# A change to a kernel

A Trainium2 kernel in raw Bass. Each change is traced through the code before it is run; then its result is given, and at the end why.

## The inputs

From the reference program:

~~~python
kernel_name = 'mk_dlrm_tower_d1_rec_r8_0ac960'
~~~

The reference program's inputs, by name, type and shape:

~~~text
dense_ctx: float32 [512, 16]
ids: int32 [512, 39]
tbl_0: float32 [125000, 16]
tbl_1: float32 [1250, 16]
tbl_2: float32 [12500, 16]
tbl_3: float32 [1000, 16]
tbl_4: float32 [1250, 16]
tbl_5: float32 [1250, 16]
tbl_6: float32 [1000, 16]
tbl_7: float32 [1000, 16]
tbl_8: float32 [12500, 16]
tbl_9: float32 [1000, 16]
tbl_10: float32 [12500, 16]
tbl_11: float32 [12500, 16]
tbl_12: float32 [125000, 16]
tbl_13: float32 [12500, 16]
tbl_14: float32 [1250, 16]
tbl_15: float32 [125000, 16]
tbl_16: float32 [12500, 16]
tbl_17: float32 [1000, 16]
tbl_18: float32 [12500, 16]
tbl_19: float32 [125000, 16]
tbl_20: float32 [1000, 16]
tbl_21: float32 [12500, 16]
tbl_22: float32 [12500, 16]
tbl_23: float32 [1250, 16]
tbl_24: float32 [125000, 16]
tbl_25: float32 [12500, 16]
tbl_26: float32 [1000, 16]
tbl_27: float32 [1000, 16]
tbl_28: float32 [12500, 16]
tbl_29: float32 [1250, 16]
tbl_30: float32 [1250, 16]
tbl_31: float32 [125000, 16]
tbl_32: float32 [1000, 16]
tbl_33: float32 [125000, 16]
tbl_34: float32 [12500, 16]
tbl_35: float32 [125000, 16]
tbl_36: float32 [1250, 16]
tbl_37: float32 [1000, 16]
tbl_38: float32 [125000, 16]
W_top1: float32 [272, 512]
b_top1: float32 [512]
W_top2: float32 [512, 256]
b_top2: float32 [256]
W_top3: float32 [256, 1]
L0_rec_w0: float32 [39, 39, 128]
L0_rec_w1: float32 [39, 64, 128]
L0_rec_w2: float32 [39, 64, 128]
L0_rec_b0: float32 [128]
L0_rec_b1: float32 [128]
L0_rec_b2: float32 [128]
~~~

## The kernel

This version passes the check below. Parts that the changes do not touch are left out, as marked.

~~~python
import concourse.bass as bass
from concourse import mybir
from contextlib import ExitStack
BATCH, FIELDS, DIM = 512, 39, 16
PART = 128
OUT = 128
KEEP = OUT // 2
SUB = 32
N = DIM * SUB
CHUNKS = BATCH // SUB
BY = PART // SUB
GATHERS = -(-FIELDS // BY)
ROT = FIELDS // 2 + 1
ROT_PER_TILE = PART // FIELDS
T0 = -(-ROT // ROT_PER_TILE)
TURN = FIELDS + 1
ROWS0 = ROT_PER_TILE * TURN
LAST0 = (ROT - (T0 - 1) * ROT_PER_TILE) * TURN
T1 = -(-FIELDS // 2)
SKEW = 11
LAST = T1 - 1
TIMES = 5
LINES = TIMES * FIELDS
GT = 2
G0 = -(-T0 // GT)
G1 = T1 // GT
GROUPS = {0: G0, 1: G1, 2: G1}
KIND = {0: "vwww", 1: "vgwwvgwwvw", 2: "gvwgvwwvww"}
TAKEN = {0: (1, 0, 2, 3), 1: (2, 0, 1, 3, 6, 4, 5, 7, 9, 8), 2: (2, 1, 0, 5, 4, 3, 6, 8, 7, 9)}
WHOLE_SLOTS = 4
RAW_SLOTS = 2
PART_SLOTS = {"v": 2, "g": 2}
LAG = 2
SECTION = 4
EARLY = 3
SECTIONS = T1 // SECTION
STORES = 2 * BY
FOLDS = 3
FIRST_ROWS, FIRST_KEPT = 11, 2
H1, H2, DENSE = 512, 256, 16
DENSE_AT = (0, 32, 64)
DENSE_ROWS = DENSE_AT[-1] + DENSE
def tiles_of(layer, g):
    return range(GT * g, min(T0 if layer == 0 else T1 - 1, GT * g + GT))
def groups_of(layer, kind):
    return [g for g in range(GROUPS[layer]) if KIND[layer][g] in kind]
def whole_tiles(layer):
    return [t for g in groups_of(layer, "w") for t in tiles_of(layer, g)]
def split_tiles(layer):
    return [t for g in groups_of(layer, "vg") for t in tiles_of(layer, g)]
def tower(nc, A, fields, out):
    fp32, fp32r, i32 = mybir.dt.float32, mybir.dt.float32r, mybir.dt.int32
    ALU, ACT = mybir.AluOpType, mybir.ActivationFunctionType
    RELU = ACT.Relu
    with ExitStack() as ctx:
        def sb(name, shape, dt=fp32):
            return ctx.enter_context(nc.sbuf_tensor(name, shape, dt))
        def bank(name):
            return ctx.enter_context(nc.psum_tensor(name, [PART, N], fp32))
        def sem(name):
            return ctx.enter_context(nc.semaphore(name))
        W = {n: len(whole_tiles(n)) for n in range(3)}
        P0, P1, P2 = (len(split_tiles(n)) for n in range(3))
        PARTS = P0 + P1 + P2 + 2
# ... lines 65 to 68 left out
        bias = sb("bias", [PART, 3])
# ... lines 70 to 79 left out
        bc = [sb(f"bc{n}", [PART, T1, N]) for n in range(2)]
        whole = sb("whole", [PART, WHOLE_SLOTS, GT, N])
        raw = sb("raw", [PART, RAW_SLOTS, GT, N])
        high = {k: sb(f"high_{k}", [PART, PART_SLOTS[k], GT, N], fp32r) for k in "vg"}
        low = {k: sb(f"low_{k}", [PART, PART_SLOTS[k], GT, N], fp32r) for k in "vg"}
        stack_raw = sb("stack_raw", [PART, N])
        stack = sb("stack", [PART, N], fp32r)
        direct = [sb("direct01", [PART, N]), sb("direct2", [PART, N])]
        halves = [sb(f"sum{n}", [PART, n * SUB]) for n in (8, 4, 2)]
        logits = sb("logits", [PART, 2, BATCH])
        dense = logits[:, :, :].rearrange("p a b -> p (a b)")[:, 0:BATCH // PART * DENSE_ROWS].rearrange("p (j r) -> p j r", r=DENSE_ROWS)
        dense_parts = sb("dense_parts", [DENSE_ROWS, BATCH], fp32r)
        rows = bc[1][:, :, :].rearrange("p a n -> p (a n)").rearrange("p (t s) -> p t s", s=OUT)
        to_split = rows[:, 0:PARTS, :]
# ... lines 94 to 102 left out
        xk = [bank(f"xk{n}") for n in range(2)]
        left = bank("left")
        raw_bank = ctx.enter_context(nc.psum_tensor("raw_bank", [PART, GT, N], fp32))
# ... lines 106 to 121 left out
        gathered = [sem(f"gathered{n}") for n in range(2)]
# ... lines 123 to 129 left out
        bc_in = [[sem(f"bc_in{b}_{n}") for n in range(SECTIONS)] for b in range(2)]
        whole_ready = sem("whole_ready")
        whole_free = sem("whole_free")
        raw_ready = {k: sem(f"raw_ready_{k}") for k in "vg"}
        high_ready = {k: sem(f"high_ready_{k}") for k in "vg"}
        low_ready = {k: sem(f"low_ready_{k}") for k in "vg"}
        parts_free = {k: sem(f"parts_free_{k}") for k in "vg"}
        stack_ready = sem("stack_ready")
        stack_high = sem("stack_high")
        stack_low = sem("stack_low")
        stack_free = sem("stack_free")
        x_ready = [sem(f"x_ready{n}") for n in range(2)]
        d_ready = [sem(f"d_ready{n}") for n in range(3)]
        d_free = [sem(f"d_free{n}") for n in range(3)]
        folded = sem("folded")
        dense_zero = sem("dense_zero")
        dense_in = sem("dense_in")
        dense_t = sem("dense_t")
        dense_high = sem("dense_high")
        top_high = sem("top_high")
# ... lines 150 to 159 left out
        CHUNK_ROWS = LINES * N
        ROWS = (ROWS0, PART, PART)
        PHASES = range(1, CHUNKS)
        IN = range(CHUNKS)
        STEPS = [(0, 0), (1, 0), (0, 1), (2, 0), (0, 2), (1, 1)]
        STEPS += [(layer, p + 2 - layer) for p in PHASES for layer in range(3) if p + 2 - layer in IN]
        EACH = [(layer, c, g) for layer, c in STEPS for g in range(GROUPS[layer])]
        NO = {k: {x: n for n, x in enumerate(x for x in EACH if KIND[x[0]][x[2]] == k)} for k in "wvg"}
        WHOLE_NO = NO["w"]
        STACK_NO = {x: n for n, x in enumerate(x for x in STEPS if x[0])}
        FOLDED = [(0, 0), (1, 0), (0, 1), (0, 2), (1, 1)]
        FOLDED += [x for p in range(1, CHUNKS + 1) for x in ((2, p - 1), (0, p + 2), (1, p + 1)) if x[1] in IN]
        FOLD_NO = {x: n for n, x in enumerate(FOLDED)}
        PART_AT = {(layer, t): n for n, (layer, t) in enumerate((m, t) for m in range(3) for t in split_tiles(m))}
        WHOLE_AT = {(m, t): n for m in range(3) for n, t in enumerate(whole_tiles(m))}
        def wholes_to(layer, c):
            return max(WHOLE_NO[layer, c, h] for h in groups_of(layer, "w")) + 1
        def multiplied(engine, layer, c, g):
            for kind, ready in (("w", whole_ready), ("v", raw_ready["v"]), ("g", raw_ready["g"])):
                done = [NO[kind][layer, c, h] for h in groups_of(layer, kind) if h <= g]
                if done:
                    engine.wait_ge(ready, max(done) + 1)
        def turn_bank(c):
            return z[1] if c == 3 else z[2]
        def layer0_read(engine, c):
            multiplied(engine, 0, c, G0 - 1)
        def store_rows(queue, c, part):
            at, turns, again = c * CHUNK_ROWS, GATHERS * N, FIELDS * N
            first, width = (0, PART) if part == 0 else (PART // DIM, (GATHERS - PART // DIM) * DIM)
            for f in range(BY):
                if part and f == BY - 1:
                    width = (FIELDS - f * GATHERS - first) * DIM
                queue.dma_start(bass.AP(fields.tensor, at + f * turns + first * N, [[SUB, width], [again, TIMES], [1, SUB]]),
                                xt[0:width, part, None, f * SUB:(f + 1) * SUB].to_broadcast([width, TIMES, SUB])).then_inc(stored, 16)
        @block.sync
        def _(sp):
# ... lines 196 to 202 left out
            def store(c):
                sp.wait_ge(xt_ready, 2 * (c + 1))
                store_rows(sp, c, 0)
                if c:
                    store_rows(sp, c, 1)
                sp.wait_ge(stored, (c + 1) * 16 * STORES)
            def load_rotations(c):
# ... lines 210 to 214 left out
                for r in range(ROT_PER_TILE):
                    src = bass.AP(fields.tensor, at, [[N, TURN], [1, N]])
                    sp.dma_start(rep[r * TURN:(r + 1) * TURN, :], src).then_inc(rep_in, 16)
                if c > 1:
                    layer0_read(sp, c - 1)
# ... lines 220 to 222 left out
            def load_broadcasts(c, sections=range(SECTIONS)):
# ... lines 224 to 236 left out
                if c >= 2:
                    sp.wait_ge(stack_ready, STACK_NO[2, c - 2] + 1)
                for half in range(2):
                    src = bass.AP(fields.tensor, at + (SKEW * LAST % FIELDS) * N, [[N, KEEP], [1, N]])
                    sp.dma_start(bc[b][half * KEEP:(half + 1) * KEEP, LAST, :], src).then_inc(bc_in[b][SECTIONS - 1], 16)
            store(0)
            load_rotations(0)
# ... lines 244 to 255 left out
            multiplied(sp, 2, CHUNKS - 2, G1 - 1)
            sp.wait_ge(stack_ready, STACK_NO[2, CHUNKS - 2] + 1)
            sp.dma_start(wt1[:, :, :], A["W_top1"][0:2 * OUT, :].rearrange("(t p) n -> p t n", p=PART)).then_inc(top_in, 16)
            for row in DENSE_AT:
                sp.dma_start(wt1_dense[row:row + DENSE, :, :], A["W_top1"][2 * OUT:2 * OUT + DENSE, :].rearrange("p (a s) -> p a s", s=OUT)).then_inc(top_in, 16)
            sp.dma_start(wt2[:, :, :], A["W_top2"].rearrange("(t p) n -> p t n", p=PART)).then_inc(top_in, 16)
            sp.wait_ge(y_ready, 1)
# ... lines 263 to 265 left out
        def _(pool):
            pool.memset(dense[:, :, :], 0.0).then_inc(dense_zero, 1)
            pool.memset(ident[:, :], 0.0).then_inc(ident_zero, 1)
            pool.wait_ge(ident_zero, 1)
            pool.affine_select(out=ident[:, :], in_=ident[:, :], compare_op=ALU.not_equal, fill=1.0,
                               base=0, pattern=[[-1, PART]], channel_multiplier=1).then_inc(ident_ready, 1)
            pool.wait_ge(ids_in, 32)
            pool.tensor_tensor(rows_all[:, :, :], ids_all[:, :, :], base[:, None, :].to_broadcast([PART, CHUNKS, GATHERS]), ALU.add).then_inc(rows_ready, 1)
            pool.wait_ge(rows_ready, 1)
            def gather(c, columns=range(GATHERS)):
                if c >= 2:
                    pool.wait_ge(transposed, c - 1)
                for j in columns:
                    pool.indirect_dma_start(emb[c % 2][:, j * DIM:(j + 1) * DIM], None, A["tables"],
                                            bass.IndirectOffsetOnAxis(rows_all[:, c, j:j + 1], 0)).then_inc(gathered[c % 2], 16)
            def landed(c):
                pool.wait_ge(gathered[c % 2], (c // 2 + 1) * 16 * GATHERS)
            def landed_early(c):
                pool.wait_ge(gathered[c % 2], (c // 2 * GATHERS + EARLY) * 16)
            issued = {"folds": 0, "stacks": 0, "lows": 0}
            def own_done():
                if issued["folds"]:
                    pool.wait_ge(folded, FOLDS * issued["folds"])
                if issued["stacks"]:
                    pool.wait_ge(stack_low, issued["stacks"])
                if issued["lows"]:
                    pool.wait_ge(low_ready["g"], issued["lows"])
            def stack_part(layer, c):
                own_done()
                pool.wait_ge(stack_high, STACK_NO[layer, c] + 1)
                pool.tensor_tensor(stack[KEEP:PART, :], stack_raw[KEEP:PART, :], stack[KEEP:PART, :], ALU.subtract).then_inc(stack_low, 1)
                issued["stacks"] += 1
            def low_part(layer, c, i):
                k, m = NO["g"][layer, c, groups_of(layer, "g")[i]], ROWS[layer]
                own_done()
                issued["lows"] += 1
                pool.wait_ge(high_ready["g"], k + 1)
                pool.tensor_tensor(low["g"][0:m, k % PART_SLOTS["g"]], raw[0:m, k % RAW_SLOTS], high["g"][0:m, k % PART_SLOTS["g"]], ALU.subtract).then_inc(low_ready["g"], 1)
            def low_parts(layer, c):
                for i in range(len(groups_of(layer, "g"))):
                    low_part(layer, c, i)
            def fold(layer, c):
                n = FOLDS * FOLD_NO[layer, c]
                part = (slice(0, KEEP), slice(KEEP, PART), slice(0, PART))[layer]
                column = layer // 2
                src, width = direct[column], N // 2
                own_done()
                pool.wait_ge(d_ready[layer], c + 1)
                pool.tensor_tensor(halves[0][part, :], src[part, 0:width], src[part, width:2 * width], ALU.add).then_inc(d_free[layer], 1)
                pool.wait_ge(d_free[layer], c + 1)
                pool.tensor_tensor(halves[1][part, :], halves[0][part, 0:width // 2], halves[0][part, width // 2:width], ALU.add).then_inc(folded, 1)
                pool.wait_ge(folded, n + 1)
                pool.tensor_tensor(halves[2][part, :], halves[1][part, 0:width // 4], halves[1][part, width // 4:width // 2], ALU.add).then_inc(folded, 1)
                pool.wait_ge(folded, n + 2)
                pool.tensor_tensor(logits[part, column, c * SUB:(c + 1) * SUB], halves[2][part, 0:SUB], halves[2][part, SUB:2 * SUB], ALU.add).then_inc(folded, 1)
                issued["folds"] += 1
            for c in range(3):
                gather(c)
            landed(1)
            landed(2)
            fold(0, 0)
            low_parts(1, 0)
            stack_part(1, 0)
            own_done()
            gather(3)
            landed(3)
            fold(1, 0)
            low_parts(2, 0)
            fold(0, 1)
            stack_part(2, 0)
            own_done()
            gather(4, range(EARLY))
            landed_early(4)
            low_parts(1, 1)
            stack_part(1, 1)
            own_done()
            gather(4, range(EARLY, GATHERS))
            landed(4)
            fold(0, 2)
            fold(1, 1)
            for p in range(1, CHUNKS + 1):
                if p + 4 in IN:
                    own_done()
                    gather(p + 4, range(EARLY))
                    landed_early(p + 4)
                fold(2, p - 1)
                if p + 1 in IN:
                    low_parts(1, p + 1)
                if p + 4 in IN:
                    own_done()
                    gather(p + 4, range(EARLY, GATHERS))
                    landed(p + 4)
                if p + 1 in IN:
                    stack_part(1, p + 1)
                if p in IN:
                    low_parts(2, p)
                if p + 2 in IN:
                    fold(0, p + 2)
                if p + 1 in IN:
                    fold(1, p + 1)
                if p in IN:
                    stack_part(2, p)
        @block.scalar
        def _(act):
            act.dma_start(base[:, :], A["base"]).then_inc(ids_in, 16)
            for layer in range(3):
                act.dma_start(bias[:, layer:layer + 1], A[f"L0_rec_b{layer}"].rearrange("(s a) -> s a", a=1)).then_inc(small_in, 16)
            act.wait_ge(dense_zero, 1)
            for row in DENSE_AT:
# ... lines 375 to 379 left out
            def turned(c):
                act.wait_ge(transposed, c + 1)
                if c:
                    act.wait_ge(stored, c * 16 * STORES)
                rest = GATHERS * DIM - PART
                turn = turn_bank(c)
                act.activation(xt[:, 0, :], turn[:, 0:PART], ACT.Copy).then_inc(xt_ready, 1)
                act.activation(xt[0:rest, 1, :], turn[0:rest, PART:2 * PART], ACT.Copy).then_inc(xt_ready, 1)
            def left_factor(c):
                act.wait_ge(rep_in, (c + 1) * 16 * ROT_PER_TILE)
                layer0_read(act, c - 1)
                act.activation(left0, rep[:, :], ACT.Copy).then_inc(left_ready, 1)
            def high_parts(layer, c, first=0, end=GATHERS):
                for g in groups_of(layer, "vg")[first:end]:
                    kind = KIND[layer][g]
                    k, m, slots = NO[kind][layer, c, g], ROWS[layer], PART_SLOTS[kind]
                    src = raw_bank[0:m] if kind == "v" else raw[0:m, k % RAW_SLOTS]
                    act.wait_ge(raw_ready[kind], k + 1)
                    if k >= slots:
                        act.wait_ge(parts_free[kind], k + 1 - slots)
                    act.activation(high[kind][0:m, k % slots], src, ACT.Copy).then_inc(high_ready[kind], 1)
            def stack_part(layer, c):
                n = STACK_NO[layer, c]
                act.wait_ge(stack_ready, n + 1)
                if n:
                    act.wait_ge(stack_free, n)
                act.activation(stack[:, :], stack_raw[:, :], ACT.Copy).then_inc(stack_high, 1)
            def kept(layer):
                for half in range(2):
                    act.activation(xk[layer][half * KEEP:(half + 1) * KEEP, :], z[layer][0:KEEP, :], RELU, bias=bias[0:KEEP, layer:layer + 1]).then_inc(x_ready[layer], 1)
            def layer0_out(c):
                act.wait_ge(whole_free, wholes_to(0, c))
                if c:
                    act.wait_ge(d_free[0], c)
                else:
                    kept(0)
                act.activation(direct[0][0:KEEP, :], z[0][KEEP:OUT, :], RELU, bias=bias[KEEP:OUT, 0:1]).then_inc(d_ready[0], 1)
                if c:
                    act.wait_ge(stack_ready, STACK_NO[1, c - 1] + 1)
                    kept(0)
            def layer1_direct(c):
                act.wait_ge(stack_free, STACK_NO[1, c] + 1)
                if c:
                    act.wait_ge(d_free[1], c)
                act.activation(direct[0][KEEP:OUT, :], z[1][KEEP:OUT, :], RELU, bias=bias[KEEP:OUT, 1:2]).then_inc(d_ready[1], 1)
            def layer1_kept(c):
                if c:
                    act.wait_ge(stack_ready, STACK_NO[2, c - 1] + 1)
                kept(1)
            def layer2_out(c):
                act.wait_ge(stack_free, STACK_NO[2, c] + 1)
                if c:
                    act.wait_ge(d_free[2], c)
                act.activation(direct[1][:, :], z[2][:, :], RELU, bias=bias[:, 2:3]).then_inc(d_ready[2], 1)
            act.wait_ge(small_in, 48)
            act.wait_ge(dense_t, 1)
            act.activation(dense_parts[:, :], dense_bank[0:DENSE_ROWS, :], ACT.Copy).then_inc(dense_high, 1)
            act.wait_ge(w0_ready, 2)
            act.activation(w_high[0:ROWS0, 0:P0, :], to_split[0:ROWS0, 0:P0, :], ACT.Copy).then_inc(w_high_ready, 1)
            act.wait_ge(split_in, 16)
# ... lines 440 to 464 left out
            for p in range(1, CHUNKS + 1):
# ... lines 466 to 470 left out
                if p == CHUNKS:
                    act.wait_ge(top_in, 80)
                    act.wait_ge(stack_free, STACK_NO[1, CHUNKS - 1] + 1)
                    act.activation(wt1_parts, wt1_dense, ACT.Copy).then_inc(top_high, 1)
                layer2_out(p - 1)
                if p + 1 in IN:
                    high_parts(1, p + 1, 0, 2)
                if p + 3 in IN:
                    turned(p + 3)
                if p + 1 in IN:
                    high_parts(1, p + 1, 2)
                    stack_part(1, p + 1)
                if p in IN:
                    high_parts(2, p, 0, 2)
                if p + 2 in IN:
                    layer0_out(p + 2)
                if p in IN:
                    high_parts(2, p, 2, 3)
                if p + 1 in IN:
                    layer1_direct(p + 1)
                if p in IN:
                    high_parts(2, p, 3)
                if p + 3 in IN:
                    left_factor(p + 3)
                if p in IN:
                    stack_part(2, p)
                if p + 1 in IN:
                    layer1_kept(p + 1)
            act.wait_ge(small_top_in, 48)
            act.wait_ge(whole_free, len(WHOLE_NO))
            for m in range(H1 // PART):
                act.wait_ge(h1_done, m + 1)
                act.activation(h1[:, m, :], h1_banks[m], RELU, bias=bt1[:, m:m + 1]).then_inc(h1_ready, 1)
            for m in range(H2 // PART):
                act.wait_ge(h2_done, m + 1)
                act.activation(h2[:, m, :], z[1 + m][:, :], RELU, bias=bt2[:, m:m + 1]).then_inc(h2_ready, 1)
            act.wait_ge(y_done, 1)
            act.activation(y, xk[0][0:1, :], ACT.Copy).then_inc(y_ready, 1)
        @block.vector
        def _(dve):
            dve.wait_ge(w0_in, 48)
            nc.vector.tensor_tensor(w[0][0:ROWS0, :, :], w[0][0:ROWS0, :, :], w0_rev[0:ROWS0, 0:W[0], :], ALU.add).then_inc(w0_ready, 1)
            nc.vector.tensor_tensor(to_split[0:ROWS0, 0:P0, :], to_split[0:ROWS0, 0:P0, :], w0_rev[0:ROWS0, W[0]:T0, :], ALU.add).then_inc(w0_ready, 1)
            dve.wait_ge(w_high_ready, 1)
            dve.wait_ge(w0_ready, 2)
            nc.vector.tensor_tensor(w_low[0:ROWS0, 0:P0, :], to_split[0:ROWS0, 0:P0, :], w_high[0:ROWS0, 0:P0, :], ALU.subtract).then_inc(w_low_ready, 1)
            dve.wait_ge(split_in, 16)
            dve.wait_ge(w_high_ready, 2)
            nc.vector.tensor_tensor(w_low[:, P0:PARTS, :], to_split[:, P0:PARTS, :], w_high[:, P0:PARTS, :], ALU.subtract).then_inc(w_low_ready, 1)
            lower = slice(DENSE_AT[1], DENSE_AT[1] + DENSE)
            dve.wait_ge(dense_high, 1)
            nc.vector.tensor_tensor(dense_parts[lower, :], dense_bank[lower, :], dense_parts[lower, :], ALU.subtract).then_inc(dense_ready, 1)
            pending = []
            def low_part(layer, c, g):
                k, m, slots = NO["v"][layer, c, g], ROWS[layer], PART_SLOTS["v"]
                dve.wait_ge(high_ready["v"], k + 1)
                nc.vector.tensor_tensor(low["v"][0:m, k % slots], raw_bank[0:m], high["v"][0:m, k % slots], ALU.subtract).then_inc(low_ready["v"], 1)
            def lows(age):
                for x in pending:
                    x[0] += 1
                while pending and pending[0][0] >= age:
                    low_part(*pending.pop(0)[1])
            def product(layer, c, g, left, right):
                m = ROWS[layer]
                if KIND[layer][g] == "v":
                    k = NO["v"][layer, c, g]
                    if k:
                        dve.wait_ge(low_ready["v"], k)
                    else:
                        dve.wait_ge(dense_ready, 1)
                    nc.vector.tensor_tensor(raw_bank[0:m], left, right, ALU.mult).then_inc(raw_ready["v"], 1)
                    pending.append([-1, (layer, c, g)])
                elif KIND[layer][g] == "g":
                    k = NO["g"][layer, c, g]
                    if k >= RAW_SLOTS:
                        dve.wait_ge(low_ready["g"], k + 1 - RAW_SLOTS)
                    nc.vector.tensor_tensor(raw[0:m, k % RAW_SLOTS], left, right, ALU.mult).then_inc(raw_ready["g"], 1)
                else:
                    n = WHOLE_NO[layer, c, g]
                    if n >= WHOLE_SLOTS:
                        dve.wait_ge(whole_free, n + 1 - WHOLE_SLOTS)
                    tiles = tiles_of(layer, g)
                    rows = LAST0 if layer == 0 and T0 - 1 in tiles else m
                    nc.vector.tensor_tensor(whole[0:rows, n % WHOLE_SLOTS, 0:len(tiles)], left, right, ALU.mult).then_inc(whole_ready, 1)
            def layer0(c):
                if c:
                    dve.wait_ge(left_ready, c)
                else:
                    dve.wait_ge(rep_in, 16 * ROT_PER_TILE)
                left = left0 if c else rep
                dve.wait_ge(rot_first, (c + 1) * 16)
                for g in range(G0):
                    if g == 1:
                        dve.wait_ge(rot_rest, (c + 1) * 16)
                    tiles = tiles_of(0, g)
                    m = LAST0 if T0 - 1 in tiles else ROWS0
                    product(0, c, g, rot[0:m, tiles[0]:tiles[-1] + 1, :], left[0:m, None, :].to_broadcast([m, len(tiles), N]))
                    lows(LAG)
            def fields_layer(layer, c):
                b, x = c % 2, xk[layer - 1]
                dve.wait_ge(x_ready[layer - 1], 2 * (c + 1))
                for g in range(G1):
                    if layer == 1 and g % (SECTION // GT) == 0:
                        n = g // (SECTION // GT)
                        dve.wait_ge(bc_in[b][n], (c // 2 + 1) * (16 if n < SECTIONS - 1 else 48))
                    tiles = tiles_of(layer, g)
                    product(layer, c, g, bc[b][:, tiles[0]:tiles[-1] + 1, :], x[:, None, :].to_broadcast([PART, len(tiles), N]))
                    lows(LAG)
                n = STACK_NO[layer, c]
                if n:
                    dve.wait_ge(stack_low, n)
                nc.vector.tensor_tensor(stack_raw[:, :], bc[b][:, LAST, :], x[:, :], ALU.mult).then_inc(stack_ready, 1)
                lows(LAG)
            for layer, c in STEPS:
                if layer:
                    fields_layer(layer, c)
                else:
                    layer0(c)
            lows(-2)
            dve.wait_ge(top_high, 1)
            lower = slice(DENSE_AT[2], DENSE_AT[2] + DENSE)
            nc.vector.tensor_tensor(wt1_parts[lower, :, :], wt1_dense[lower, :, :], wt1_parts[lower, :, :], ALU.subtract).then_inc(top_parts, 1)
        @block.tensor
        def _(pe):
            def transposes(c):
                pe.wait_ge(gathered[c % 2], (c // 2 + 1) * 16 * GATHERS)
                if c:
                    pe.wait_ge(xt_ready, 2 * c)
                if c == 3:
                    pe.wait_ge(x_ready[1], 2)
                    pe.wait_ge(d_ready[1], 1)
                elif c > 3:
                    pe.wait_ge(d_ready[2], c - 3)
                turn = turn_bank(c)
                nc.tensor.transpose(turn[:, 0:PART], emb[c % 2][:, 0:PART], ident[:, :])
                rest = GATHERS * DIM - PART
                nc.tensor.transpose(turn[0:rest, PART:2 * PART], emb[c % 2][:, PART:PART + rest], ident[:, :]).then_inc(transposed, 1)
            def split_group(layer, c, g):
                kind, m = KIND[layer][g], ROWS[layer]
                k, slots = NO[kind][layer, c, g], PART_SLOTS[kind]
                pe.wait_ge(low_ready[kind], k + 1)
                for u, t in enumerate(tiles_of(layer, g)):
                    n, out_z = PART_AT[layer, t], z[layer][:, :]
                    first = t == GT * TAKEN[layer][0]
                    nc.tensor.matmul(out_z, w_high[0:m, n, :], high[kind][0:m, k % slots, u], start=first, stop=False)
                    nc.tensor.matmul(out_z, w_low[0:m, n, :], high[kind][0:m, k % slots, u], start=False, stop=False)
                    ins = nc.tensor.matmul(out_z, w_high[0:m, n, :], low[kind][0:m, k % slots, u], start=False, stop=False)
                ins.then_inc(parts_free[kind], 1)
            def whole_group(layer, c, g):
                k = WHOLE_NO[layer, c, g]
                pe.wait_ge(whole_ready, k + 1)
                for u, t in enumerate(tiles_of(layer, g)):
                    m = LAST0 if layer == 0 and t == T0 - 1 else ROWS[layer]
                    ins = nc.tensor.matmul(z[layer][:, :], w[layer][0:m, WHOLE_AT[layer, t], :], whole[0:m, k % WHOLE_SLOTS, u],
                                           start=(t == GT * TAKEN[layer][0]), stop=(layer == 0 and t == T0 - 1))
                ins.then_inc(whole_free, 1)
            def stacked(layer, c):
                n = PARTS - 3 + layer
                pe.wait_ge(stack_low, STACK_NO[layer, c] + 1)
                nc.tensor.matmul(z[layer][:, :], w_high[:, n, :], stack[:, :], start=False, stop=False)
                nc.tensor.matmul(z[layer][:, :], w_low[:, n, :], stack[:, :], start=False, stop=True).then_inc(stack_free, 1)
            def keep_busy(times):
                for _ in range(times):
                    nc.tensor.matmul(z[1][:, :], ident[:, :], w[1][:, 0:N // OUT, :], start=True, stop=True)
            def one_layer(layer, c):
                if c:
                    pe.wait_ge(d_ready[layer], c)
                    if layer < 2:
                        pe.wait_ge(x_ready[layer], 2 * c)
                if (layer, c) == (1, 1):
                    pe.wait_ge(xt_ready, 8)
                if layer == 2:
                    pe.wait_ge(xt_ready, 2 * min(CHUNKS, c + 4) if c else 6)
                for g in TAKEN[layer]:
                    if KIND[layer][g] == "w":
# ... lines 646 to 672 left out
            pe.wait_ge(top_parts, 1)
            pe.wait_ge(xt_ready, 2 * CHUNKS)
            pe.wait_ge(x_ready[0], 2 * CHUNKS)
            pe.wait_ge(d_ready[0], CHUNKS)
            for m in range(H1 // PART):
                nc.tensor.matmul(h1_banks[m], wt1_parts[:, m, :], dense_parts[:, :], start=True, stop=False)
            for at, width, last in ((0, BATCH - SUB, False), (BATCH - SUB, SUB, True)):
                pe.wait_ge(folded, FOLDS * (FOLD_NO[2, CHUNKS - 1 if last else CHUNKS - 2] + 1))
                if not last:
                    pe.wait_ge(folded, FOLDS * (FOLD_NO[1, CHUNKS - 2] + 1))
                for m in range(H1 // PART):
                    for t in range(2):
                        ins = nc.tensor.matmul(h1_banks[m][:, at:at + width], wt1[:, t, m * PART:(m + 1) * PART], logits[:, t, at:at + width],
                                               start=False, stop=(last and t == 1))
                    if last:
                        ins.then_inc(h1_done, 1)
            pe.wait_ge(x_ready[1], 2 * CHUNKS)
            pe.wait_ge(d_ready[1], CHUNKS)
            pe.wait_ge(d_ready[2], CHUNKS)
            for t in range(H1 // PART):
                pe.wait_ge(h1_ready, t + 1)
                for m in range(H2 // PART):
                    ins = nc.tensor.matmul(z[1 + m][:, :], wt2[:, t, m * PART:(m + 1) * PART], h1[:, t, :], start=(t == 0), stop=(t == H1 // PART - 1))
                    if t == H1 // PART - 1:
                        ins.then_inc(h2_done, 1)
            pe.wait_ge(stack_ready, len(STACK_NO))
            for t in range(H2 // PART):
                pe.wait_ge(h2_ready, t + 1)
                ins = nc.tensor.matmul(xk[0][0:1, :], wt3[:, t:t + 1], h2[:, t, :], start=(t == 0), stop=(t == H2 // PART - 1))
            ins.then_inc(y_done, 1)
def kernel(**inputs):
    import numpy as _np
    import concourse.bacc as _bacc
    from concourse import mybir as _mybir
    from concourse.bass_utils import run_bass_kernel_spmd as _run
    nc = _bacc.Bacc("TRN2", target_bir_lowering=False, num_devices=1)
    given = {k: _np.ascontiguousarray(v) for k, v in inputs.items()
             if k not in ("L0_rec_w0", "L0_rec_w1", "L0_rec_w2", "ids") and not k.startswith("tbl_")}
    tables = [_np.asarray(inputs[f"tbl_{f}"]) for f in range(FIELDS)]
    given["tables"] = _np.concatenate(tables, axis=0)
    starts = [0]
    for t in tables:
# ... lines 715 to 739 left out
    for name, a in given.items():
        arrays["in_" + name] = a
        aps[name] = nc.dram_tensor("in_" + name, a.shape, _mybir.dt.from_np(a.dtype), kind="ExternalInput").ap()
    fields = nc.dram_tensor("fields", (CHUNKS * LINES * N,), _mybir.dt.float32).ap()
    out = nc.dram_tensor("out_y", (BATCH, 1), _mybir.dt.float32, kind="ExternalOutput").ap()
# ... lines 745 to 748 left out
~~~

## The check

Each version is built for the chip and then run in the instruction-level simulator with its race detector on. The run must end, and the outputs must be finite and agree with the reference within bounds. A version can fail by a data race, a semaphore race, a deadlock, NaN or inf, wrong values, a read of memory that it has not written, or a refusal by the build. The simulator fills memory that was never written with NaN and refuses most reads of bytes that still belong to an earlier tile. The race detector takes semaphore waits and drains, with what follows from them, as order. Queue order serves between TensorE's matmuls and transposes, except in the row-tile case below; on another engine it does not order a compute instruction's write after an earlier compute instruction's read, whatever the distance. It also counts as data races, when nothing orders them, two engines on one PSUM bank and 32-partition quadrant, reads included; two matmuls from different row tiles of one tiling mode into one bank and quadrant; and two Pool instructions in which different Q7 cores both read or both write the same 16 partitions, the cores being counted from each operand's start partition. A wait on an engine's compute instruction covers its earlier compute instructions. Most reads of SBUF or PSUM bytes last written under another tensor's name are refused, padding included.

## Change 1, to the kernel above

~~~diff
--- before.py
+++ after.py
@@ -25,14 +25,14 @@
 G0 = -(-T0 // GT)
 G1 = T1 // GT
 GROUPS = {0: G0, 1: G1, 2: G1}
-KIND = {0: "vwww", 1: "vgwwvgwwvw", 2: "gvwgvwwvww"}
-TAKEN = {0: (1, 0, 2, 3), 1: (2, 0, 1, 3, 6, 4, 5, 7, 9, 8), 2: (2, 1, 0, 5, 4, 3, 6, 8, 7, 9)}
+KIND = {0: "vwww", 1: "vgwwvwgvww", 2: "gvwgvgwvww"}
+TAKEN = {0: (1, 0, 2, 3), 1: (0, 1, 2, 3, 4, 5, 6, 8, 7, 9), 2: (2, 1, 0, 3, 4, 6, 5, 8, 7, 9)}
 WHOLE_SLOTS = 4
 RAW_SLOTS = 2
 PART_SLOTS = {"v": 2, "g": 2}
 LAG = 2
+HALF_TILE_AT = 8
 SECTION = 4
-EARLY = 3
 SECTIONS = T1 // SECTION
 STORES = 2 * BY
 FOLDS = 3
@@ -84,7 +84,8 @@
         low = {k: sb(f"low_{k}", [PART, PART_SLOTS[k], GT, N], fp32r) for k in "vg"}
         stack_raw = sb("stack_raw", [PART, N])
         stack = sb("stack", [PART, N], fp32r)
-        direct = [sb("direct01", [PART, N]), sb("direct2", [PART, N])]
+        direct01 = [sb(f"direct01_{n}", [PART, N]) for n in range(2)]
+        direct2 = sb("direct2", [PART, N])
         halves = [sb(f"sum{n}", [PART, n * SUB]) for n in (8, 4, 2)]
         logits = sb("logits", [PART, 2, BATCH])
         dense = logits[:, :, :].rearrange("p a b -> p (a b)")[:, 0:BATCH // PART * DENSE_ROWS].rearrange("p (j r) -> p j r", r=DENSE_ROWS)
@@ -140,7 +141,8 @@
         stack_free = sem("stack_free")
         x_ready = [sem(f"x_ready{n}") for n in range(2)]
         d_ready = [sem(f"d_ready{n}") for n in range(3)]
-        d_free = [sem(f"d_free{n}") for n in range(3)]
+        d_free01 = sem("d_free01")
+        d_free2 = sem("d_free2")
         folded = sem("folded")
         dense_zero = sem("dense_zero")
         dense_in = sem("dense_in")
@@ -167,8 +169,8 @@
         NO = {k: {x: n for n, x in enumerate(x for x in EACH if KIND[x[0]][x[2]] == k)} for k in "wvg"}
         WHOLE_NO = NO["w"]
         STACK_NO = {x: n for n, x in enumerate(x for x in STEPS if x[0])}
-        FOLDED = [(0, 0), (1, 0), (0, 1), (0, 2), (1, 1)]
-        FOLDED += [x for p in range(1, CHUNKS + 1) for x in ((2, p - 1), (0, p + 2), (1, p + 1)) if x[1] in IN]
+        FOLDED = [("01", 0), ("01", 1)]
+        FOLDED += [x for p in range(1, CHUNKS + 1) for x in (("2", p - 1), ("01", p + 1)) if x[1] in IN]
         FOLD_NO = {x: n for n, x in enumerate(FOLDED)}
         PART_AT = {(layer, t): n for n, (layer, t) in enumerate((m, t) for m in range(3) for t in split_tiles(m))}
         WHOLE_AT = {(m, t): n for m in range(3) for n, t in enumerate(whole_tiles(m))}
@@ -278,92 +280,78 @@
                 for j in columns:
                     pool.indirect_dma_start(emb[c % 2][:, j * DIM:(j + 1) * DIM], None, A["tables"],
                                             bass.IndirectOffsetOnAxis(rows_all[:, c, j:j + 1], 0)).then_inc(gathered[c % 2], 16)
-            def landed(c):
-                pool.wait_ge(gathered[c % 2], (c // 2 + 1) * 16 * GATHERS)
-            def landed_early(c):
-                pool.wait_ge(gathered[c % 2], (c // 2 * GATHERS + EARLY) * 16)
-            issued = {"folds": 0, "stacks": 0, "lows": 0}
-            def own_done():
-                if issued["folds"]:
-                    pool.wait_ge(folded, FOLDS * issued["folds"])
-                if issued["stacks"]:
-                    pool.wait_ge(stack_low, issued["stacks"])
-                if issued["lows"]:
-                    pool.wait_ge(low_ready["g"], issued["lows"])
             def stack_part(layer, c):
-                own_done()
                 pool.wait_ge(stack_high, STACK_NO[layer, c] + 1)
-                pool.tensor_tensor(stack[KEEP:PART, :], stack_raw[KEEP:PART, :], stack[KEEP:PART, :], ALU.subtract).then_inc(stack_low, 1)
-                issued["stacks"] += 1
+                pool.tensor_tensor(stack[0:KEEP, :], stack_raw[0:KEEP, :], stack[0:KEEP, :], ALU.subtract).then_inc(stack_low, 1)
             def low_part(layer, c, i):
                 k, m = NO["g"][layer, c, groups_of(layer, "g")[i]], ROWS[layer]
-                own_done()
-                issued["lows"] += 1
                 pool.wait_ge(high_ready["g"], k + 1)
                 pool.tensor_tensor(low["g"][0:m, k % PART_SLOTS["g"]], raw[0:m, k % RAW_SLOTS], high["g"][0:m, k % PART_SLOTS["g"]], ALU.subtract).then_inc(low_ready["g"], 1)
-            def low_parts(layer, c):
-                for i in range(len(groups_of(layer, "g"))):
-                    low_part(layer, c, i)
-            def fold(layer, c):
-                n = FOLDS * FOLD_NO[layer, c]
-                part = (slice(0, KEEP), slice(KEEP, PART), slice(0, PART))[layer]
-                column = layer // 2
-                src, width = direct[column], N // 2
-                own_done()
-                pool.wait_ge(d_ready[layer], c + 1)
-                pool.tensor_tensor(halves[0][part, :], src[part, 0:width], src[part, width:2 * width], ALU.add).then_inc(d_free[layer], 1)
-                pool.wait_ge(d_free[layer], c + 1)
-                pool.tensor_tensor(halves[1][part, :], halves[0][part, 0:width // 2], halves[0][part, width // 2:width], ALU.add).then_inc(folded, 1)
+            def sums(n, src, column, c, read, read_to):
+                width = N // 2
+                pool.tensor_tensor(halves[0][:, :], src[:, 0:width], src[:, width:2 * width], ALU.add).then_inc(read, 1)
+                pool.wait_ge(read, read_to)
+                pool.tensor_tensor(halves[1][:, :], halves[0][:, 0:width // 2], halves[0][:, width // 2:width], ALU.add).then_inc(folded, 1)
                 pool.wait_ge(folded, n + 1)
-                pool.tensor_tensor(halves[2][part, :], halves[1][part, 0:width // 4], halves[1][part, width // 4:width // 2], ALU.add).then_inc(folded, 1)
+                pool.tensor_tensor(halves[2][:, :], halves[1][:, 0:width // 4], halves[1][:, width // 4:width // 2], ALU.add).then_inc(folded, 1)
                 pool.wait_ge(folded, n + 2)
-                pool.tensor_tensor(logits[part, column, c * SUB:(c + 1) * SUB], halves[2][part, 0:SUB], halves[2][part, SUB:2 * SUB], ALU.add).then_inc(folded, 1)
-                issued["folds"] += 1
+                pool.tensor_tensor(logits[:, column, c * SUB:(c + 1) * SUB], halves[2][:, 0:SUB], halves[2][:, SUB:2 * SUB], ALU.add).then_inc(folded, 1)
+            def fold01(c):
+                pool.wait_ge(d_ready[0], c + 1)
+                pool.wait_ge(d_ready[1], c + 1)
+                sums(FOLDS * FOLD_NO["01", c], direct01[c % 2], 0, c, d_free01, c + 1)
+            def fold2(c):
+                pool.wait_ge(d_ready[2], c + 1)
+                sums(FOLDS * FOLD_NO["2", c], direct2, 1, c, d_free2, c + 1)
             for c in range(3):
                 gather(c)
-            landed(1)
-            landed(2)
-            fold(0, 0)
-            low_parts(1, 0)
+            low_part(1, 0, 0)
+            gather(3, range(0, 2))
+            low_part(1, 0, 1)
+            gather(3, range(2, 5))
             stack_part(1, 0)
-            own_done()
-            gather(3)
-            landed(3)
-            fold(1, 0)
-            low_parts(2, 0)
-            fold(0, 1)
+            low_part(2, 0, 0)
+            gather(3, range(5, 8))
+            low_part(2, 0, 1)
+            gather(3, range(8, GATHERS))
+            low_part(2, 0, 2)
+            fold01(0)
             stack_part(2, 0)
-            own_done()
-            gather(4, range(EARLY))
-            landed_early(4)
-            low_parts(1, 1)
+            gather(4, range(0, 3))
+            low_part(1, 1, 0)
+            gather(4, range(3, 6))
+            low_part(1, 1, 1)
+            gather(4, range(6, 8))
             stack_part(1, 1)
-            own_done()
-            gather(4, range(EARLY, GATHERS))
-            landed(4)
-            fold(0, 2)
-            fold(1, 1)
+            gather(4, range(8, GATHERS))
+            fold01(1)
             for p in range(1, CHUNKS + 1):
-                if p + 4 in IN:
-                    own_done()
-                    gather(p + 4, range(EARLY))
-                    landed_early(p + 4)
-                fold(2, p - 1)
-                if p + 1 in IN:
-                    low_parts(1, p + 1)
-                if p + 4 in IN:
-                    own_done()
-                    gather(p + 4, range(EARLY, GATHERS))
-                    landed(p + 4)
-                if p + 1 in IN:
+                more, third, second = p + 4 in IN, p + 1 in IN, p in IN
+                if more:
+                    gather(p + 4, range(0, 3))
+                fold2(p - 1)
+                if third:
+                    low_part(1, p + 1, 0)
+                if more:
+                    gather(p + 4, range(3, 5))
+                if third:
+                    low_part(1, p + 1, 1)
+                if more:
+                    gather(p + 4, range(5, 6))
+                if third:
                     stack_part(1, p + 1)
-                if p in IN:
-                    low_parts(2, p)
-                if p + 2 in IN:
-                    fold(0, p + 2)
-                if p + 1 in IN:
-                    fold(1, p + 1)
-                if p in IN:
+                if second:
+                    low_part(2, p, 0)
+                    low_part(2, p, 1)
+                if more:
+                    gather(p + 4, range(6, 9))
+                if second:
+                    low_part(2, p, 2)
+                if more:
+                    gather(p + 4, range(9, GATHERS))
+                if third:
+                    fold01(p + 1)
+                if second:
                     stack_part(2, p)
         @block.scalar
         def _(act):
@@ -409,19 +397,19 @@
                     act.activation(xk[layer][half * KEEP:(half + 1) * KEEP, :], z[layer][0:KEEP, :], RELU, bias=bias[0:KEEP, layer:layer + 1]).then_inc(x_ready[layer], 1)
             def layer0_out(c):
                 act.wait_ge(whole_free, wholes_to(0, c))
-                if c:
-                    act.wait_ge(d_free[0], c)
-                else:
+                if c >= 2:
+                    act.wait_ge(d_free01, c - 1)
+                if not c:
                     kept(0)
-                act.activation(direct[0][0:KEEP, :], z[0][KEEP:OUT, :], RELU, bias=bias[KEEP:OUT, 0:1]).then_inc(d_ready[0], 1)
+                act.activation(direct01[c % 2][0:KEEP, :], z[0][KEEP:OUT, :], RELU, bias=bias[KEEP:OUT, 0:1]).then_inc(d_ready[0], 1)
                 if c:
                     act.wait_ge(stack_ready, STACK_NO[1, c - 1] + 1)
                     kept(0)
             def layer1_direct(c):
                 act.wait_ge(stack_free, STACK_NO[1, c] + 1)
-                if c:
-                    act.wait_ge(d_free[1], c)
-                act.activation(direct[0][KEEP:OUT, :], z[1][KEEP:OUT, :], RELU, bias=bias[KEEP:OUT, 1:2]).then_inc(d_ready[1], 1)
+                if c >= 2:
+                    act.wait_ge(d_free01, c - 1)
+                act.activation(direct01[c % 2][KEEP:OUT, :], z[1][KEEP:OUT, :], RELU, bias=bias[KEEP:OUT, 1:2]).then_inc(d_ready[1], 1)
             def layer1_kept(c):
                 if c:
                     act.wait_ge(stack_ready, STACK_NO[2, c - 1] + 1)
@@ -429,8 +417,8 @@
             def layer2_out(c):
                 act.wait_ge(stack_free, STACK_NO[2, c] + 1)
                 if c:
-                    act.wait_ge(d_free[2], c)
-                act.activation(direct[1][:, :], z[2][:, :], RELU, bias=bias[:, 2:3]).then_inc(d_ready[2], 1)
+                    act.wait_ge(d_free2, c)
+                act.activation(direct2[:, :], z[2][:, :], RELU, bias=bias[:, 2:3]).then_inc(d_ready[2], 1)
             act.wait_ge(small_in, 48)
             act.wait_ge(dense_t, 1)
             act.activation(dense_parts[:, :], dense_bank[0:DENSE_ROWS, :], ACT.Copy).then_inc(dense_high, 1)
@@ -474,22 +462,22 @@
                     act.activation(wt1_parts, wt1_dense, ACT.Copy).then_inc(top_high, 1)
                 layer2_out(p - 1)
                 if p + 1 in IN:
-                    high_parts(1, p + 1, 0, 2)
+                    high_parts(1, p + 1, 0, 3)
                 if p + 3 in IN:
                     turned(p + 3)
                 if p + 1 in IN:
-                    high_parts(1, p + 1, 2)
+                    high_parts(1, p + 1, 3)
                     stack_part(1, p + 1)
                 if p in IN:
                     high_parts(2, p, 0, 2)
                 if p + 2 in IN:
                     layer0_out(p + 2)
                 if p in IN:
-                    high_parts(2, p, 2, 3)
+                    high_parts(2, p, 2, 4)
                 if p + 1 in IN:
                     layer1_direct(p + 1)
                 if p in IN:
-                    high_parts(2, p, 3)
+                    high_parts(2, p, 4)
                 if p + 3 in IN:
                     left_factor(p + 3)
                 if p in IN:
@@ -566,21 +554,26 @@
                     m = LAST0 if T0 - 1 in tiles else ROWS0
                     product(0, c, g, rot[0:m, tiles[0]:tiles[-1] + 1, :], left[0:m, None, :].to_broadcast([m, len(tiles), N]))
                     lows(LAG)
+            def half_tile(layer, c):
+                b, n = c % 2, STACK_NO[layer, c]
+                if layer == 1:
+                    dve.wait_ge(bc_in[b][SECTIONS - 1], (c // 2 + 1) * 48)
+                if n:
+                    dve.wait_ge(stack_low, n)
+                nc.vector.tensor_tensor(stack_raw[:, :], bc[b][:, LAST, :], xk[layer - 1][:, :], ALU.mult).then_inc(stack_ready, 1)
+                lows(LAG)
             def fields_layer(layer, c):
                 b, x = c % 2, xk[layer - 1]
                 dve.wait_ge(x_ready[layer - 1], 2 * (c + 1))
                 for g in range(G1):
+                    if g == HALF_TILE_AT:
+                        half_tile(layer, c)
                     if layer == 1 and g % (SECTION // GT) == 0:
                         n = g // (SECTION // GT)
                         dve.wait_ge(bc_in[b][n], (c // 2 + 1) * (16 if n < SECTIONS - 1 else 48))
                     tiles = tiles_of(layer, g)
                     product(layer, c, g, bc[b][:, tiles[0]:tiles[-1] + 1, :], x[:, None, :].to_broadcast([PART, len(tiles), N]))
                     lows(LAG)
-                n = STACK_NO[layer, c]
-                if n:
-                    dve.wait_ge(stack_low, n)
-                nc.vector.tensor_tensor(stack_raw[:, :], bc[b][:, LAST, :], x[:, :], ALU.mult).then_inc(stack_ready, 1)
-                lows(LAG)
             for layer, c in STEPS:
                 if layer:
                     fields_layer(layer, c)
@@ -677,9 +670,9 @@
             for m in range(H1 // PART):
                 nc.tensor.matmul(h1_banks[m], wt1_parts[:, m, :], dense_parts[:, :], start=True, stop=False)
             for at, width, last in ((0, BATCH - SUB, False), (BATCH - SUB, SUB, True)):
-                pe.wait_ge(folded, FOLDS * (FOLD_NO[2, CHUNKS - 1 if last else CHUNKS - 2] + 1))
+                pe.wait_ge(folded, FOLDS * (FOLD_NO["2", CHUNKS - 1 if last else CHUNKS - 2] + 1))
                 if not last:
-                    pe.wait_ge(folded, FOLDS * (FOLD_NO[1, CHUNKS - 2] + 1))
+                    pe.wait_ge(folded, FOLDS * (FOLD_NO["01", CHUNKS - 1] + 1))
                 for m in range(H1 // PART):
                     for t in range(2):
                         ins = nc.tensor.matmul(h1_banks[m][:, at:at + width], wt1[:, t, m * PART:(m + 1) * PART], logits[:, t, at:at + width],
@@ -705,7 +698,7 @@
     import concourse.bacc as _bacc
     from concourse import mybir as _mybir
     from concourse.bass_utils import run_bass_kernel_spmd as _run
-    nc = _bacc.Bacc("TRN2", target_bir_lowering=False, num_devices=1)
+    nc = _bacc.Bacc("TRN2", target_bir_lowering=False, num_devices=1, dynamic_dma_scratch_size=8192)
     given = {k: _np.ascontiguousarray(v) for k, v in inputs.items()
              if k not in ("L0_rec_w0", "L0_rec_w1", "L0_rec_w2", "ids") and not k.startswith("tbl_")}
     tables = [_np.asarray(inputs[f"tbl_{f}"]) for f in range(FIELDS)]
~~~

### Trace

1. Hunks in order.
- Constants: `KIND` and `TAKEN` change for layers 1 and 2; `HALF_TILE_AT = 8` is added; `EARLY` goes.
- `direct` becomes `direct01[0..1]` and `direct2`, one more [128, 512] fp32 tile.
- `d_free[0..2]` becomes `d_free01` and `d_free2`.
- `FOLDED` and `FOLD_NO` are keyed "01" and "2".
- Pool: `landed`, `landed_early` and `own_done` are removed; `stack_part` moves to partitions 0:64; folds become `sums` over all 128 partitions of `halves`; gathers are interleaved.
- ACT: writes to `direct01[c % 2]` and `direct2` with the new waits; the `high_parts` ranges shift.
- DVE: the `stack_raw` product moves into `half_tile`, before group 8.
- PE: the `folded` waits use the new keys.
- `Bacc` gets `dynamic_dma_scratch_size=8192`.

2. Constants. `T1` = 20, `G1` = 10, `CHUNKS` = 16, `GATHERS` = 10, `SECTIONS` = 5. Layer 1 "vgwwvwgvww" has v = 0, 4, 7 and g = 1, 6, five split groups. Layer 2 "gvwgvgwvww" has v = 1, 4, 7 and g = 0, 3, 5, six split groups where there were five. Pool issues two `low_part` for layer 1 and three for layer 2, which matches. ACT's ranges (0,3),(3,end) and (0,2),(2,4),(4,end) cover five and six groups. Group 9 holds tile 18 only and stays "w" in both layers, as the `0:len(tiles)` slice needs.

3. Space and host side. `direct01` adds 2 KiB per partition. `P2` grows from 10 to 12 tiles while `W[2]` falls by two, and the scratch request is 8 KiB against the 16 KiB reserve stated in the Trainium skill, "SBUF — State Buffer". The other allocations and the host packing of the weights (lines 65 to 68, 70 to 79, 94 to 102, 715 to 739) are left out, so no total is formed. The matmul tail of `one_layer` and the ACT prologue (lines 440 to 464) are left out too.

4. Is `direct01` written before it is read? `fold01(c)` waits `d_ready[0] >= c + 1` and `d_ready[1] >= c + 1`, which follow the ACT writes of partitions 0:64 and 64:128 of `direct01[c % 2]`. For the rewrite, `layer0_out(2)` writes slot 0 after `d_free01 >= 1`, the first add of `fold01(0)`; `layer0_out(15)` waits for 14, the read by `fold01(13)` of slot 1. `layer1_direct` has the same wait. `layer2_out(c)` waits `d_free2 >= c`. These close on the quoted waits.

5. The removed `own_done` carried three waits: `folded`, `stack_low` and `low_ready["g"]`. The first, `folded >= FOLDS * issued["folds"]`, stood before every fold. Within one `sums` call the reads are ordered: `read >= read_to`, `folded >= n + 1`, `folded >= n + 2`. Between calls, `halves[0]` is rewritten after a reader that the `n + 1` wait covered, and `halves[1]` after a reader that the `n + 2` wait covered. `halves[2]` is read by the fourth instruction, which raises `folded` to n + 3. No printed Pool line now waits for n + 3. Does another wait cover it before the next write of `halves[2]`?

6. The next call's second add is a later Pool instruction. `pool.wait_ge(read, read_to)` in the next call waits on that call's first add, and the check states that a wait on an engine's compute instruction covers its earlier compute instructions. For `fold01(0)` (n = 0) then `fold01(1)` (n = 3): the wait `d_free01 >= 2` covers the `logits` add of the first call, and the write of `halves[2]` comes two instructions later. The same holds for `fold2(15)`, n = 93, through `d_free2 >= 16`. The suspicion of step 5 is closed.

7. Pool operands. `sums` uses start partition 0 for every operand; `stack_part` now uses 0:64; `low_part` uses `0:m`. Every Pool tensor operand therefore maps core k to partitions 16k onward, so no two different cores read or write the same 16 partitions. The old 64-start operands are gone. All operands are in SBUF.

8. Values of `stack`. `stack_raw` holds the same product in both halves: `bc[b][.., LAST, :]` is loaded twice from one `src`, and `kept` writes both halves of `xk` from `z[0:KEEP]`. Before, the high part sat in 0:64 and the low part in 64:128; now they swap. The matmuls sum over all 128 rows, so the result is unchanged only if the weight slot repeats its rows in both halves; that packing is left out.

9. The moved product writes `stack_raw` after `stack_low >= n`, which follows the Pool read and, through `stack_high`, the ACT read. But `stack_ready` now fires before groups 8 and 9 are multiplied, and those still read `x = xk[layer - 1]` and `bc[b]`. Before the change `stack_ready` came after every product and so marked the end of those reads. Which waiters relied on that?

10. `bc`: the printed end of the SP block adds `multiplied(sp, 2, CHUNKS - 2, G1 - 1)` beside `stack_ready`. The printed wait in `load_broadcasts` guards only the `LAST` slice, which `half_tile` itself reads; the section waits are left out.

11. `xk[0]`: `layer0_out(c)` waits `stack_ready >= STACK_NO[1, c - 1] + 1` and then `kept(0)` overwrites it. `STEPS` begins (0,0), (1,0), (0,1), (2,0), (0,2), (1,1), (0,3), (1,2), (2,1), (0,4). For c = 1, the first wait `whole_free >= wholes_to(0, 1)` follows DVE's (0,1) products, issued after (1,0), so the reads are covered. For c = 2, DVE runs (0,2) before (1,1), so `wholes_to(0, 2)` does not cover (1,1). If the prologue calls `layer0_out(2)` with only `stack_ready >= 3`, groups 8 and 9 of (1,1) are open; that call order is left out.

12. Steady loop, p = 1. `layer0_out(3)` overwrites `xk[0]`, read by (1,2). Earlier in the trip ACT waited `raw_ready` for groups 0 and 1 of (2,1), which DVE issues after all of (1,2), so that closes. `layer1_kept(2)` overwrites `xk[1]`, read by (2,1). Its wait is `stack_ready >= STACK_NO[2, 1] + 1`, the half tile before group 8. The earlier ACT waits reach: `high_parts(2, 1, 4)` up to group 7; `layer1_direct(2)` layer 1 only; `left_factor(4)` DVE's (0,3); `stack_part(2, 1)` the same `stack_ready` and `stack_free` of (1,2). `rep_in` for chunk 4 passes through SP waits that are partly left out; the printed one, `layer0_read(sp, c - 1)`, is on layer 0 and comes after the `rep` loads. No printed line orders DVE's reads of `xk[1]` in groups 8 and 9 of (2,1) before ACT's write.

13. Those accesses are an ACT write and a DVE read of one PSUM bank, all quadrants. The Trainium skill, "PSUM — Partial Sum Buffer", states that such a pair collides and must be guarded by a semaphore. DVE's group 8 product waits only on `whole_free`, and nothing delays `kept(1)` past it. The gap repeats for p = 1 to 14; the wait in `layer1_kept(1)` against (2,0) has the same form, but what ACT has waited for before it is left out.

14. Deadlock. Pool's `stack_part(2, p)` follows `fold01(p + 1)`, whose `d_ready[1]` ACT raises in `layer1_direct(p + 1)` before its own `stack_part(2, p)`; the orders agree. The full cycle through PE is not traceable with `one_layer` partly left out.

15. Weighing. The fold buffers and `halves` close. The unordered write of `xk[1]` against groups 8 and 9 follows from the printed lines on every schedule, at the latest at p = 1; the `xk[0]` gap at c = 2 may come earlier. A build refusal, or a hang that stops the engines before these accesses, would precede it but has no printed cause. The forecast is a data race on the `xk` banks.

Verdict before the run: it fails with a data race (chance of passing: 6 in 100).

### Result

The version failed with a data race.

~~~text
PsumBankConflict: PSUM bank conflict (core 0): Activation WRITE(xk0) and the earlier DVE READ(xk0) both use PSUM bank 3, partitions 0-31, and nothing orders them: the earlier instruction is DVE instruction #60 and engine Activation is only synchronized with DVE instructions through #59.
Prior Instruction I-2933 : DVE TensorTensor wait:S[whole_free]>=18 out=[dt.float32@whole_set+1024:[[4096, 128], [1, 1024]]] in=[dt.float32@bc1_set+8192:[[10240, 128], [1, 1024]], dt.float32@xk0_set:[[512, 128], [0, 2], [1, 512]]] op=AluOpType.mult  update:S[whole_ready]++1
Current Instruction I-1857 : ACT Activation wait:S[stack_ready]>=3 out=[dt.float32@xk0_set:[[512, 64], [1, 512]]] in=[dt.float32@z0_set:[[512, 64], [1, 512]], dt.float32@bias_set:[[3, 64], [1, 1]], 1, 0] func=ActivationFunctionType.Relu  update:S[x_ready0]++1
~~~

## Trying a fix

Steps 9, 11 and 12 of the trace found this fault. In the message ACT's `stack_ready` >= 3 is `STACK_NO[1, 1] + 1` in `layer0_out(2)`; DVE #60, with `whole_free` >= 18, is group 8 of (1,1), number 21. `layer1_kept` repeats the slip on `xk[1]`.

~~~diff
--- before.py
+++ after.py
@@ -404,5 +404,5 @@
                 act.activation(direct01[c % 2][0:KEEP, :], z[0][KEEP:OUT, :], RELU, bias=bias[KEEP:OUT, 0:1]).then_inc(d_ready[0], 1)
                 if c:
-                    act.wait_ge(stack_ready, STACK_NO[1, c - 1] + 1)
+                    act.wait_ge(whole_ready, WHOLE_NO[1, c - 1, G1 - 1] + 1)
                     kept(0)
             def layer1_direct(c):
@@ -413,5 +413,5 @@
             def layer1_kept(c):
                 if c:
-                    act.wait_ge(stack_ready, STACK_NO[2, c - 1] + 1)
+                    act.wait_ge(whole_ready, WHOLE_NO[2, c - 1, G1 - 1] + 1)
                 kept(1)
             def layer2_out(c):
~~~

Group 9 is "w" in both layers and is the last DVE read of its `xk` bank, so its `whole_ready` count covers group 8 and the half tile too. The early half tile stays. The new risk is a hang: before group 9 of layer 1, DVE waits for the high part of group 7, which the printed loop issues earlier, as the left-out prologue likely does. Left-out broadcast waits or the scratch size may hide another fault. Passing is more likely than not. Chance of passing: 75 in 100.

The patched version passed the check.

The run confirms that the patched version, with both waits in, passes the simulated check; it was not run on a chip. The patch cures the fault: each wait now counts the last DVE product that reads the bank. No run tested the `layer1_kept` line alone. ACT now waits until group 9 is done, so neither `kept` nor what ACT issues after it overlaps groups 8 and 9; the early half tile stays. The forecast guessed at the left-out prologue and broadcast waits. PE's closing `stack_ready` wait needs no mending: the half tile of (2, 15) follows every read of `xk[0]`.

## Why change 1 failed

The rule that decides is the check's own: two engines on one PSUM bank and quadrant need an order, reads included. Before the change the `stack_raw` product came after all ten groups, so the one `stack_ready` wait covered every DVE read of the bank.

A chip would be harmed whenever the two overlap (not run): the Trainium skill, "PSUM — Partial Sum Buffer", states that such a pair raises a collision error and corrupts data. Even without an overlap in time, a write of `xk[0]` that lands before group 8 or 9 has read it gives that product the next chunk's values.

The trace in hindsight. Step 9 decided it, and holds. Step 11 named the reported pair but left it open because the ACT prologue is left out; the message settles that the gap is real. Step 15 rested on the `xk[1]` gap of step 12 and allowed that the `xk[0]` gap may come earlier; the message reports `xk[0]`, and no run shows the other.

Step 13's remark on `layer1_kept(1)` depends on the left-out prologue and stays unsettled. Steps 3, 8, 10 and 14 stopped at left-out lines; the pass of the patched version settles space and weight packing for the check, and the `bc` waits and deadlock for that version.

To carry over. When an instruction that increments a semaphore moves earlier in its engine's loop, list every wait on that semaphore and check whether it also stood for the end of the instructions now issued after it. Here the waits before `kept` relied on `stack_ready` to mark the last read of an `xk` bank.
